# A change to a kernel

A Trainium2 kernel in raw Bass. Each change is traced through the code before it is run; then its result is given, and at the end why.

## The inputs

From the reference program:

~~~python
kernel_name = 'mk_metaformer_d2_conv_nhwc768_r4_4c4161'
~~~

The reference program's inputs, by name, type and shape:

~~~text
x: float32 [8, 16, 16, 192]
L0_conv_qkv_w: float32 [576, 192]
L0_conv_qkv_b: float32 [576]
L0_conv_proj_w: float32 [192, 192]
L0_conv_proj_b: float32 [192]
L0_conv_rel_pos_h: float32 [27, 16]
L0_conv_rel_pos_w: float32 [27, 16]
L0_ffn_in_weight: float32 [768, 192]
L0_ffn_in_bias: float32 [768]
L0_ffn_out_weight: float32 [768, 192]
L1_conv_w1: complex64 [4, 48, 48]
L1_conv_b1: complex64 [4, 48]
L1_conv_w2: complex64 [4, 48, 48]
L1_conv_b2: complex64 [4, 48]
L1_conv_Wb: float32 [192, 192]
L1_conv_bb: float32 [192]
L1_ffn_gate_w: float32 [8, 192]
L1_ffn_w1: float32 [8, 192, 768]
L1_ffn_b1: float32 [8, 768]
L1_ffn_w2: float32 [8, 768, 192]
L1_ffn_b2: float32 [8, 192]
~~~

## The kernel

This version passes the check below. Parts that the changes do not touch are left out, as marked.

~~~python
from contextlib import ExitStack
import concourse.bass as bass
from concourse import mybir
F32 = mybir.dt.float32
BF16 = mybir.dt.bfloat16
I32 = mybir.dt.int32
ALU = mybir.AluOpType
ACT = mybir.ActivationFunctionType
X = mybir.AxisListType.X
ds = bass.ds
P = 128
NIMG = 8
SIDE = 16
TOK = SIDE * SIDE
NTOK = NIMG * TOK
NT = NTOK // P
D = 192
C = 96
WS = 14
WIN = WS * WS
NH = 12
HD = 16
NPAIR = NH // 2
MAINC = WS * SIDE
EDGE = TOK - WIN
PAD0 = P
PAD1 = WIN - PAD0
KBLK = TOK + PAD1
KCOLS = PAD0 + NIMG * KBLK
HALF = 64
KROWS = HALF + 48
AUG = 48
BLK = 48
CPLX = HALF + BLK
HID = 768
HT = HID // P
FREQ = SIDE * (SIDE // 2 + 1)
FT = FREQ // 2
NE = 8
NTILE = 39
CAP = NTOK + P
FREE = NE * CAP
GROUPS = NT // 4
# ... lines 44 to 53 left out
MAX_BANKS = (0, 1, 7)
SCORE_BANKS = (2, 3, 4)
LINKS = 31
EARLY = 9
# ... lines 58 to 65 left out
def metaformer(nc, a, out):
    with ExitStack() as ctx:
        def sb(name, shape, dt=F32, stack=ctx):
            return stack.enter_context(nc.sbuf_tensor(name, shape, dt))
        def sem(name):
            return ctx.enter_context(nc.semaphore(name))
        def dram(name, shape, dt=F32):
            return nc.dram_tensor(name, shape, dt, kind="Internal").ap()
        ps = ctx.enter_context(nc.psum_tensor("ps", [P, 8, 512], F32))
        q_d = [dram(f"q_d{k}", (D, NTOK), dt) for k, dt in enumerate((F32, BF16))]
        k_d = [dram(f"k_d{k}", (D, KCOLS), dt) for k, dt in enumerate((F32, BF16))]
        rel_d = [[dram(f"rel{r}_d{k}", (NH * WS, NTOK), dt) for r in "hw"] for k, dt in enumerate((F32, BF16))]
        o_d = dram("o_d", (D, NTOK))
        xs_d = dram("xs_d", (FREE + P, DX))
        x = sb("x", [P, NT, D])
        ident = sb("ident", [P, P])
        stat = sb("stat", [P, NT, 6])
        mv = sb("mv", [P, NT, 2])
        rstd = sb("rstd", [P, NT])
# ... lines 85 to 89 left out
        qa = sb("qa", [KROWS, 2, NTOK], stack=att)
        qb = sb("qb", [KROWS, 2, NTOK], BF16, stack=att)
        ka = sb("ka", [KROWS, 2, KCOLS], stack=att)
        kb = sb("kb", [KROWS, 2, KCOLS], BF16, stack=att)
        negm = sb("negm", [P, 2, 32], stack=att)
        nege = sb("nege", [P, 2, 8], stack=att)
        mrow = sb("mrow", [16, 2, WIN], stack=att)
        erow = sb("erow", [8, 2, P], stack=att)
        pre = ExitStack()
        qt = sb("qt", [P, 2, NTOK], stack=pre)
        lowq = sb("lowq", [P, 2, NTOK], BF16, stack=pre)
# ... lines 101 to 106 left out
        rel8 = sb("rel8", [P, 2, WS, 8 * WS], stack=pre)
        rel4 = sb("rel4", [P, 2, WS, 4 * WS], stack=pre)
        rels = sb("rels", [8 * WS, 2, NTOK], stack=pre)
        xt1 = sb("xt1", [P, NIMG, 2, KBLK], stack=pre)
# ... lines 111 to 113 left out
        pt = sb("pt", [98, 8, 2 * WIN], stack=att)
# ... lines 115 to 120 left out
        def memory(offset, end):
            pos = [offset]
            def place(name, shape, dt=F32):
                t = nc.alloc_sbuf_tensor_at(name, shape, dt, offset=pos[0])
                size = 4
                for n in shape[1:]:
# ... lines 127 to 148 left out
        idft = up("idft", [FT, 2, 2, TOK])
# ... lines 150 to 152 left out
        xnp = up("xnp", [P, 4, 4, HALF])
# ... lines 154 to 171 left out
        places = down("places", [P, NT])
# ... lines 173 to 189 left out
        add_wait = down("add_wait_i", [P, 40], I32)
        wrow = down("wrow", [P, 2])
        rows3 = down("rows3", [P, 4, DX])
        carry4 = down("carry4", [1, 1])
        xtm = down("xtm", [C, 2, 512])
        xst = down("xst", [P, 2, 2, P])
# ... lines 196 to 204 stand in the diff
                 "n_stat n_aggr n_var n_sd n_inv g_n g_t g_xt g_ps gchain g_exp g_both g_col g_rank g_run g_slot g_tab sc0 sc1 "
                 "tchain free_in res_out0 res_out1 "
                 "xs_in0 xs_in1 xs_in2 xs_in3 e_t e_xt e_wc e_h e_g e_y e_yb e_place e_wd e_w e_ys added0 added1")
        s = {n: sem(n) for n in names.split()}
        from_one = ("o_ok t_exp pv o_out res t4 f_ps "
                    "a_x a_y2 a_out e_ys").split()
        block = ctx.enter_context(nc.Block())
        def rel_done(eng, r):
            eng.wait_ge(s[("relh_ok", "relw_ok")[r % 2]], (8, 5, 16, 11)[r])
        def keys_stored(eng):
# ... lines 215 to 220 stand in the diff
        def rel_copies(eng, copy, r):
            kind = r % 2
            out_ = rels[:, kind, :].rearrange("p (b t) -> p b t", b=NIMG)
            for j in range(4):
                eng.wait_ge(s["rel_ps"], 4 * r + j + 1)
                bank = ps[0:8 * WS, REL_BANKS[r][j], :]
                if kind == 0:
# ... lines 228 to 233 left out
                else:
                    cols = bank.rearrange("p (r b h) -> p r b h", r=4, b=NIMG)
                    full = out_[:, :, 0:MAINC].rearrange("p b (h w) -> p w b h", w=WS)
                    if j < 3:
                        copy(full[:, 4 * j:4 * j + 4], cols, "relw_ok")
                    else:
                        copy(full[:, 12:14], cols[:, 0:2], "relw_ok")
                        copy(out_[:, :, MAINC:].rearrange("p b (h w) -> p w b h", w=2), cols[:, 2:4], "relw_ok")
        def last_rel_copies(eng, copy, r):
            kind = r % 2
            eng.wait_ge(s[f"rel_out{kind}"], 32)
            for j in range(4):
                jj, g = j // 2, j % 2
                out_ = rels[0:4 * WS, kind, g * NTOK // 2:(g + 1) * NTOK // 2].rearrange("p (b t) -> p b t", b=4)
                eng.wait_ge(s["rel_ps"], 4 * r + j + 1)
                bank = ps[0:4 * WS, REL_BANKS[r][j], :]
                if kind == 0:
# ... lines 251 to 254 left out
                    copy(out_[:, :, MAINC + 16 * jj:MAINC + 16 * (jj + 1)].rearrange("p b (r w) -> p r b w", r=8),
                         rows[:, :, n:HALF].rearrange("p r (b w) -> p r b w", b=4), "relh_ok")
                else:
                    cols = bank.rearrange("p (r b h) -> p r b h", r=8, b=4)
                    full = out_[:, :, 0:MAINC].rearrange("p b (h w) -> p w b h", w=WS)
                    if jj == 0:
                        copy(full[:, 0:8], cols, "relw_ok")
                    else:
                        copy(full[:, 8:14], cols[:, 0:6], "relw_ok")
                        copy(out_[:, :, MAINC:].rearrange("p b (h w) -> p w b h", w=2), cols[:, 6:8], "relw_ok")
        def key_cols(b):
            return PAD0 + b * KBLK
        def head(e):
            return slice(e * HALF, e * HALF + AUG)
        def gate_bank(group):
            return 6 if group == GROUPS - 1 else 0
        def rank_bank(group):
            return 7 if group == GROUPS - 1 else 5
        @block.sync
        def _(sp):
            for name in from_one:
                sp.sem_inc(s[name], 1)
# ... lines 277 to 291 stand in the diff
                sp.dma_start(k_d[low][P:D, 0:PAD0], pad[0:HALF, 1, :]).then_inc(s["kp_out"], 16)
            for i in range(NIMG):
                u = i % 2
                cols = slice(PAD0 + i * KBLK, PAD0 + (i + 1) * KBLK)
                sp.wait_ge(s["k1_low"], 2 * i + 2)
                for low, src in enumerate((kst, lowk)):
                    sp.dma_start(k_d[low][0:P, cols], src[:, u, 0, :]).then_inc(s[f"k1_out{u}"], 16)
                    sp.dma_start(k_d[low][P:D, cols], src[last_heads(i, True), u, 1, :]).then_inc(s[f"k1_out{u}"], 16)
            sp.dma_start(xs_d[FREE:, :], a["free_rows"]).then_inc(s["free_in"], 16)
            def store_rels(r):
                kind, rows = r % 2, (slice(0, 8 * WS), slice(8 * WS, 12 * WS))[r // 2]
                n = rows.stop - rows.start
                rel_done(sp, r)
                sp.dma_start(rel_d[0][kind][rows, :], rels[0:n, kind, :]).then_inc(s[f"rel_out{kind}"], 16)
                sp.wait_ge(s[f"low_ok{r}"], 1)
                sp.dma_start(rel_d[1][kind][rows, :], lowr[0:n, kind, :]).then_inc(s[f"rel_out{kind}"], 16)
            def load_pair(p, n, low, queries_keys=True, positions=True):
                Q, K = (qb, kb) if low else (qa, ka)
                for e in range(2):
                    r = e * HALF
                    sq = s[("lb" if low else "lf") + str(n)]
                    if queries_keys:
                        sp.dma_start(Q[r:r + HD, n, :], q_d[low][ds(HD * e + 2 * HD * p, HD), :]).then_inc(sq, 16)
                        sp.dma_start(K[r:r + HD, n, :], k_d[low][ds(HD * e + 2 * HD * p, HD), :]).then_inc(sq, 16)
                    if positions:
                        for kind in range(2):
                            sp.dma_start(Q[r + HD + WS * kind:r + HD + WS * (kind + 1), n, :],
                                         rel_d[low][kind][ds(WS * e + 2 * WS * p, WS), :]).then_inc(sq, 16)
            def max_rows(p, n):
                sp.wait_ge(s["m_row_ok"], 2 * p + 2)
                for e in range(2):
                    r = e * HALF + AUG - 1
                    row = qa[r:r + 1, n, :].rearrange("o (b t) -> o b t", b=NIMG)[:, :, 0:WIN]
                    sp.dma_start(row, mrow[8 * e:8 * e + 8, n, :]).then_inc(s["m_in"], 16)
                    row = qa[r:r + 1, n, :].rearrange("o (bp par t) -> o bp par t", bp=NIMG // 2, par=2)
                    sp.dma_start(row[:, :, :, WIN:],
# ... lines 328 to 336 stand in the diff
                    first = e * HALF + HD + WS * kind
                    sp.dma_start(qb[first:first + WS, 0, :], lowr[WS * e:WS * e + WS, kind, :]
                                 ).then_inc(s["lb0"], 16)
            store_rels(0)
# ... lines 341 to 348 stand in the diff
            load_pair(1, 1, 0)
            load_pair(2, 0, 1)
            for k in range(2):
                sp.wait_ge(s[f"rel_out{k}"], 64)
            def store_outputs(p, to_dram):
                sp.wait_ge(s["o_ok"], 1 + 2 * p + 2)
                for par in range(2):
                    for e in range(2):
                        r = HALF * par + 32 * e
                        src = ot[r:r + HD, :, :].rearrange("p k t -> p (k t)").rearrange("p (bp t) -> p bp t", bp=4)
                        if to_dram:
                            dst = o_d[HD * e + 2 * HD * p:HD * e + 2 * HD * p + HD, :]
                        else:
                            first = HD * e + 2 * HD * p - C
                            dst = ao[first:first + HD, 1, :]
                        dst = dst.rearrange("p (bp t) -> p bp t", bp=4)
                        sp.dma_start(dst[:, :, TOK * par:TOK * par + TOK], src).then_inc(s["o_out"], 16)
            for p in range(NPAIR - 1):
                n = p % 2
                if p > 0:
                    sp.wait_ge(s["t_ps"], 20 * p)
                    load_pair(p + 1, 1 - n, 0)
                    store_outputs(p - 1, True)
                max_rows(p + 1, 1 - n)
                if p + 3 < NPAIR:
                    sp.wait_ge(s["m_ps"], 20 * (p + 1) + 20)
                    load_pair(p + 3, 1 - n, 1)
# ... lines 376 to 379 left out
            for k in range(2):
                sp.wait_ge(s["o_ok"], 1 + 2 * (NPAIR - 1) + k + 1)
                for par in range(2):
                    for e in range(2):
                        r = HALF * par + 32 * e
                        rows = slice(C - 2 * HD + HD * e, C - HD + HD * e)
                        dst = ao[rows, 1, 4 * TOK * k:4 * TOK * (k + 1)].rearrange("p (q par t) -> p q par t", q=2, par=2)
# ... lines 387 to 394 left out
            sp.dma_start(ab2[:], a["ab2"].broadcast_to([FT, 4 * C])).then_inc(s["moe_in"], 16)
# ... lines 396 to 398 left out
            sp.dma_start(b2e[:].rearrange("p e d -> p (e d)"), a["b2e"].broadcast_to([P, NE * D])).then_inc(s["w3_in"], 16)
            for e in range(NE):
                sp.dma_start(xs_d[e * CAP:(e + 1) * CAP, :].rearrange("(t p) d -> p t d", p=P),
                             a["free_rows"].unsqueeze(1).broadcast_to([P, CAP // P, DX])).then_inc(s["free_in"], 16)
            sp.dma_start(out[NT], a["free_rows"][:, 0:D]).then_inc(s["res_out0"], 16)
            def store_residual(group):
                sp.wait_ge(s["res"], 1 + NT + 2 * group + 2)
# ... lines 406 to 409 left out
            def load_rows(j, b, first=None):
                if first is None:
                    first = first_slot_of(j)
                sp.dma_start(xs[:, b, :], xs_d[ds(first, P), :]).then_inc(s[f"xs_in{b}"], 16)
# ... lines 414 to 416 left out
            sp.wait_ge(s["sc0"], 16 * NT)
# ... lines 418 to 425 left out
            first = first_slot_of(EARLY)
            sp.wait_ge(s["sc1"], 16 * NT)
            sp.wait_ge(s["e_ys"], 1 + EARLY - XB + 1)
            load_rows(EARLY, EARLY % XB, first)
# ... lines 430 to 439 left out
                load_rows(j, j % XB)
        @block.gpsimd
        def _(pool):
            done = [0]
            def alone(ins):
                ins.then_inc(s["zero_ok"], 1)
# ... lines 446 to 477 stand in the diff
                        vp[0:rows, nbuf, lo:hi, :, 0:HD],
                        v_all[0:rows, lo:hi, ds(p * 32, 32)].rearrange("p k (e d) -> p k e d", e=2),
                        bv[0:rows, ds(p * 32, 32)].rearrange("p (e d) -> p e d", e=2).unsqueeze(1).broadcast_to(
                            [rows, hi - lo, 2, HD]), ALU.add
                    ).then_inc(s["v_pair"], 1)
                    pool.wait_ge(s["v_pair"], p * 2 + (1 if lo == 0 else 2))
            for r in (2, 3):
                rel_done(pool, r)
                pool.wait_ge(s["lb0"], 128)
# ... lines 487 to 489 left out
            pool.wait_ge(s["v1_ok"], 2 * NIMG)
            values(0, 0)
            values(1, 1)
            lates = [0]
            def late_op(ins):
                ins.then_inc(s["ones_ok"], 1)
# ... lines 496 to 502 stand in the diff
            late_op(nc.gpsimd.memset(xnp[:, :, :, BLK:], 1.0))
            nc.gpsimd.dma_start(wproj[0:C], a["wproj"][0:C]).then_inc(s["w2_in"], 16)
            nc.gpsimd.dma_start(wproj[C:C + 1], a["wproj"][C:C + 1]).then_inc(s["w2_in"], 16)
            for dst, name in ((wb, "wb"), (win, "win"), (wout, "wout"), (dft, "dft"), (idft, "idft"), (ab1, "ab1")):
                nc.gpsimd.dma_start(dst[:], a[name]).then_inc(s["w2_in"], 16)
            nc.gpsimd.dma_start(aw1[:], a["aw1"]).then_inc(s["w2_in"], 16)
            nc.gpsimd.dma_start(aw2[:], a["aw2"]).then_inc(s["w2_in"], 16)
            pool.wait_ge(s["w2_in"], 16 * 10)
            late_op(nc.gpsimd.tensor_scalar(aw1[HALF:P, :, 0:BLK], aw1[HALF:P, :, 0:BLK], -1.0, None, ALU.mult))
            late_op(nc.gpsimd.tensor_scalar(aw2[HALF:CPLX, :, 0:BLK], aw2[HALF:CPLX, :, 0:BLK], -1.0, None, ALU.mult))
# ... lines 513 to 533 left out
            for j in range(NTILE):
# ... lines 535 to 540 left out
                if j >= 3:
                    first = pool.value_load(add_wait[0:1, j:j + 1], min_val=16, max_val=16 * NTILE)
                pool.wait_ge(s["e_ys"], 1 + j + 1)
                if j >= 3:
                    pool.wait_ge(s[f"added{1 - u}"], first)
# ... lines 546 to 558 left out
        def _(act):
            def copy(dst, src, done):
                nc.scalar.activation(dst, src, ACT.Copy).then_inc(s[done], 1)
# ... lines 562 to 568 left out
            def deviation(lo, hi):
                parts[0] += 1
                act.wait_ge(s["var_ok"], parts[0])
                nc.scalar.activation(rstd[:, lo:hi], rstd[:, lo:hi], ACT.Sqrt).then_inc(s["sd_ok"], 1)
            deviation(0, 4)
            def turned_image(i):
                act.wait_ge(s["t1"], i + 1)
                if i == NIMG - 1:
                    act.wait_ge(s["rel_ok"], 4)
                copy(xt1[:, i, :, 0:TOK], ps[:, i % 2, :].rearrange("p (c t) -> p c t", c=2), "xt1_ok")
            def queries(i):
                cols = slice(i * TOK, (i + 1) * TOK)
                rows = last_heads(i)
                act.wait_ge(s["q1_ps"], i + 1)
                nc.scalar.activation(qt[:, 0, cols], ps[:, 2 + 3 * (i % 2), 0:TOK], ACT.Identity, bias=bqk[:, 0:1]
                                     ).then_inc(s["q1_ok"], 1)
                act.wait_ge(s["b1_ps"], i + 1)
                nc.scalar.activation(qt[rows, 1, cols], ps[rows, 3 + 3 * (i % 2), 0:TOK], ACT.Identity,
                                     bias=bqk[rows, 1:2]).then_inc(s["q1_ok"], 1)
                act.wait_ge(s["q1_ok"], 2 * i + 2)
                copy(lowq[:, 0, cols], qt[:, 0, cols], "q1_low")
# ... lines 590 to 600 stand in the diff
                copy(v_all[:, 2 * NIMG + i, :], ps[:, LAST_VALUE_BANK, 0:D], "v1_ok")
                copy(v_all[0:98, 2 * i:2 * i + 2, :], ps[0:98, a_:b_ + 1, 0:D], "v1_ok")
            image_values(0)
            rel_copies(act, copy, 1)
            for i in range(1, 6):
                image_values(i)
            last_rel_copies(act, copy, 3)
            def exps(p, n, more):
                for tu in range(20):
# ... lines 610 to 612 left out
                    if tu < 4:
                        dst, src = pte[:, tu % 2, tu // 2, :], ps[:, SCORE_BANKS[tu % 3], 0:NIMG * EDGE]
                    else:
                        dst, src = pt[:, (tu - 4) % 8, :], ps[0:98, SCORE_BANKS[tu % 3], 0:2 * WIN]
                    nc.scalar.activation(dst, src, ACT.Exp).then_inc(s["t_exp"], 1)
            def turn_max(p, n):
                act.wait_ge(s["m_turned"], p + 1)
                nc.scalar.activation(mrow[:, n, :], ps[0:16, MAX_BANKS[2], 0:WIN], ACT.Copy).then_inc(s["m_row_ok"], 1)
# ... lines 621 to 645 left out
            def spectrum(it, chunks=(0, 1)):
                for c in chunks:
                    for part in range(2):
                        act.wait_ge(s["a_x"], 1 + it * 4 + 2 * c + part + 1)
                        rows = slice(HALF * part, HALF * part + HALF)
                        for e in range(2):
                            copy(xf[rows, 2 * c + e, :], ps[HALF * e:HALF * e + HALF, 2 + 2 * c + part, 0:2 * FREQ], "a_xf")
# ... lines 653 to 679 left out
            deviation(0, NT // 2)
            turned_hidden(0)
            deviation(NT // 2, NT)
# ... lines 683 to 688 left out
            deviation(0, NT - 4)
            deviation(NT - 4, NT)
# ... lines 691 to 727 left out
        def _(dve):
# ... lines 729 to 731 left out
            def normal(dst, t):
                return nc.vector.tensor_scalar(dst, x[:, ds(t, 1), :], mvf[:, ds(t * 2, 1)], rstd[:, ds(t, 1)],
                                               ALU.subtract, ALU.mult)
            parts, aggrs = [0], [0]
            def variances(n, lo, hi, eps):
                dve.wait_ge(s["stat_ok"], NT * (n - 1) + hi)
                for t in range(lo, hi):
                    nc.vector.bn_aggr(mv[:, t, :], stat[:, t, :]).then_inc(s["aggr_ok"], 1)
                aggrs[0] += hi - lo
                dve.wait_ge(s["aggr_ok"], aggrs[0])
                nc.vector.tensor_scalar(rstd[:, lo:hi], mv[:, lo:hi, 1], eps, None, ALU.add).then_inc(s["var_ok"], 1)
            def inv_std(lo, hi):
                parts[0] += 1
                dve.wait_ge(s["sd_ok"], parts[0])
                nc.vector.reciprocal(rstd[:, lo:hi], rstd[:, lo:hi]).then_inc(s["rstd_ok"], 1)
                dve.wait_ge(s["rstd_ok"], parts[0])
            nc.vector.memset(spare[:], 1.0).then_inc(s["spare_ok"], 1)
            def first_stats(j):
# ... lines 750 to 755 stand in the diff
            def normal_image(u, t):
                for k in range(2):
                    normal(xn1[:, u, k:k + 1, :], t + k).then_inc(s["n1"], 1)
            normal_image(0, 0)
# ... lines 760 to 765 stand in the diff
                nc.vector.tensor_copy(kpad[:, q, :], bias.broadcast_to([P, PAD0])).then_inc(s["pad_ok"], 1)
                nc.vector.tensor_copy(lowp[:, q, :], bias.broadcast_to([P, PAD0])).then_inc(s["pad_ok"], 1)
# ... lines 768 to 778 stand in the diff
                if i >= 2:
                    dve.wait_ge(s[f"k1_out{u}"], 64 * (i // 2))
                nc.vector.tensor_scalar(kst[:, u, 0, 0:TOK], ps[:, 4 + 3 * u, 0:TOK], bqk[:, 2:3], HD ** -0.5,
                                        ALU.add, ALU.mult).then_inc(s["k1_ok"], 1)
                dve.wait_ge(s["b1_ps"], i + 1)
                nc.vector.tensor_scalar(kst[rows, u, 1, 0:TOK], ps[rows, 3 + 3 * u, 0:TOK], bqk[rows, 3:4], HD ** -0.5,
                                        ALU.add, ALU.mult).then_inc(s["k1_ok"], 1)
                dve.wait_ge(s["k1_ok"], 2 * i + 2)
                nc.vector.tensor_copy(lowk[:, u, 0, 0:TOK], kst[:, u, 0, 0:TOK]).then_inc(s["k1_low"], 1)
                nc.vector.tensor_copy(lowk[rows, u, 1, 0:TOK], kst[rows, u, 1, 0:TOK]).then_inc(s["k1_low"], 1)
            for i in range(NIMG):
                if i + 2 < NIMG:
# ... lines 791 to 796 stand in the diff
            for r in range(2):
                rel_done(dve, r)
                copy(lowr[:, r, :], rels[:, r, :], f"low_ok{r}")
            def maxima(p, n, mu):
                dve.wait_ge(s["m_ps"], 20 * p + mu + 1)
                if mu < 16:
                    e, b = mu % 2, mu // 2
                    dst = negm[0:98, n, 8 * e + b:8 * e + b + 17:16]
                    src = ps[0:98, MAX_BANKS[mu % 3], 0:2 * WIN].rearrange("p (q k) -> p q k", q=2)
                else:
                    e, hb = mu % 2, (mu - 16) // 2
                    dst = nege[:, n, 4 * e + 2 * hb:4 * e + 2 * hb + 2]
                    src = ps[:, MAX_BANKS[mu % 3], :].rearrange("p (q k) -> p q k", q=2)
                nc.vector.tensor_reduce(dst, src, X, ALU.max, negate=True).then_inc(s["m_red"], 1)
            def by_block(t):
                return t.rearrange("p (b c) -> p b c", c=32)
            def sums_out(p, k, step):
# ... lines 814 to 820 left out
                elif step == 2:
                    dve.wait_ge(s["o_rec"], done + 1)
                    nc.vector.tensor_tensor(by_block(onr[:])[:, :, 0:HD], by_block(ott[:])[:, :, 0:HD],
                                            rinv[:].unsqueeze(2).broadcast_to([P, 16, HD]), ALU.mult
# ... lines 825 to 830 left out
            def pair(p, n):
                first = p == 0
                for mu in range(MAX_AHEAD, 20):
                    step = mu - MAX_AHEAD - INVERT_AT
                    if 0 <= step < 4 and not first:
# ... lines 836 to 873 left out
            def block_normals(n):
                for k in range(4):
                    t = n * 4 + k
                    nc.vector.tensor_scalar(xnp[:, k, :, 0:BLK], x[:, t, :].rearrange("p (n d) -> p n d", n=4),
                                            mvf[:, 2 * t:2 * t + 1], rstd[:, t:t + 1], ALU.subtract, ALU.mult
# ... lines 879 to 884 left out
            variances(2, 0, NT // 2, 1e-5)
            projected(range(4, 6))
            inv_std(0, NT // 2)
            normals(0)
            projected(range(6, 8))
            variances(2, NT // 2, NT, 1e-5)
            inv_std(NT // 2, NT)
# ... lines 892 to 895 left out
            with dve.Fori(0, GROUPS - 1) as it:
                dve.wait_ge(s["t4"], 1 + it + 1)
                normals(it + 1)
                residual("f_ps", NT // 2, it)
            variances(3, 0, NT - 4, 1e-6)
            inv_std(0, NT - 4)
            block_normals(0)
            residual("f_ps", NT // 2, GROUPS - 1)
            variances(3, NT - 4, NT, 1e-6)
            inv_std(NT - 4, NT)
# ... lines 906 to 916 left out
            def per8(v):
                return v.unsqueeze(2).broadcast_to([P, 4, NE])
# ... lines 919 to 922 left out
            def mixed(it):
                for k in range(2):
                    dve.wait_ge(s["a_out"], 1 + it * 2 + k + 1)
                    onto_residual(it * 4 + 2 * k, 6 + k, NT + it * 2 + k, 2 * k)
# ... lines 927 to 932 left out
            def token_rows(group):
# ... lines 934 to 936 left out
                for k in range(4):
                    nc.vector.tensor_scalar(rows[group][:, k:k + 1, 0:D], x[:, ds(group * 4 + k, 1), :], mv4[:, k, 0:1],
                                            rstd4[:, k:k + 1], ALU.subtract, ALU.mult).then_inc(s["g_n"], 1)
# ... lines 940 to 946 left out
            def chosen(group, it=None):
# ... lines 948 to 950 left out
                link(group, tt(g["prob"][:], g["exp"][:], per8(v4["rsum"][:]), ALU.mult))
                def pick(p_, m, k_, one):
                    link(group, red(v4[m][:], g[p_][:], X, ALU.max))
                    link(group, tt(g["eq"][:], g[p_][:], per8(v4[m][:]), ALU.is_equal))
                    link(group, tt(g["t"][:], g["eq"][:], rev[:], ALU.mult))
# ... lines 956 to 960 left out
                link(group, nc.vector.scalar_tensor_tensor(g["rest"][:], g["one1"][:], -2.0, g["prob"][:],
                                                           ALU.mult, ALU.add))
                pick("rest", "m2", "k2", "one2")
                tt(g["both"][:], g["one1"][:], g["one2"][:], ALU.add).then_inc(s["g_both"], 1)
            def shares(group):
# ... lines 966 to 968 left out
                link(group, tt(v4["w1"][:], v4["m1"][:], v4["rden"][:], ALU.mult))
                link(group, tt(v4["w2"][:], v4["m2"][:], v4["rden"][:], ALU.mult))
# ... lines 971 to 973 left out
            def slots(group):
# ... lines 975 to 977 left out
                link(group, nc.vector.tensor_tensor_scan(flat(g["cum"]), scan0[:].rearrange("p e t -> p (e t)"),
                                                         flat(g["tot"]), 0.0, ALU.mult, ALU.add))
                link(group, tt(flat(g["t"]), flat(g["cum"]), flat(g["tot"]), ALU.subtract))
                link(group, tt(g["slot"][:], by_expert(g["t"]).rearrange("p e t -> p t e"),
                               v8["next"][:].unsqueeze(1).broadcast_to([P, 4, NE]), ALU.add))
                link(group, tt(g["slot"][:], g["slot"][:],
                               ps[:, rank_bank(group), 0:4 * NE].rearrange("p (t e) -> p t e", e=NE), ALU.add))
                for k, one in enumerate(("one1", "one2")):
                    link(group, tt(g["t"][:], g["slot"][:], g[one][:], ALU.mult))
# ... lines 987 to 1058 left out
            def result(j, b, u, adds, e=None):
# ... lines 1060 to 1067 left out
                nc.vector.scalar_tensor_tensor(wrow[:, 0:1], xs[:, b, D + 3:D + 4], tile["rev"][:, ds(j, 1)],
                                               xs[:, b, D + 2:D + 3], ALU.is_equal, ALU.mult).then_inc(s["e_wd"], 1)
# ... lines 1070 to 1072 left out
                nc.vector.tensor_scalar(ys[:, u, :], yb[:], wrow[:, 1:2], None, ALU.mult).then_inc(s["e_ys"], 1)
# ... lines 1074 to 1144 left out
        def _(pe):
# ... lines 1146 to 1150 left out
            def turn_image(i):
                pe.wait_ge(s["n1"], 2 * i + 2)
                if i >= 2:
                    pe.wait_ge(s["xt1_ok"], i - 1)
# ... lines 1155 to 1158 left out
                last.then_inc(s["t1"], 1)
            def halves(q):
                return slice(HALF * q, HALF * q + HALF)
            def project_image(i):
                pe.wait_ge(s["xt1_ok"], i + 1)
                if i >= 2:
                    pe.wait_ge(s["q1_ok"], 2 * (i - 1))
                    pe.wait_ge(s["k1_ok"], 2 * (i - 1))
                bank = 2 + 3 * (i % 2)
                part = HALF * (i >= NIMG // 2)
                xt_ = xt1[:, i, :, 0:TOK]
                queries, both, keys = (ps[:, bank + m, 0:TOK] for m in range(3))
# ... lines 1171 to 1173 left out
                mm(queries, wqkv[halves(0), HALF_QK:HALF_QK + P], xt_[halves(0), 0], start=False, stop=True
                   ).then_inc(s["q1_ps"], 1)
                mm(keys, wqkv[halves(1), HALF_QK:HALF_QK + P], xt_[halves(1), 1], start=False, stop=True
                   ).then_inc(s["k1_ps"], 1)
                mm(both, wqkv[halves(0), HALF_B + part:HALF_B + part + P], xt_[halves(0), 0], start=False, stop=True
                   ).then_inc(s["b1_ps"], 1)
            def image_values(i):
                if i >= 2:
                    pe.wait_ge(s["v1_ok"], 2 * (i - 1))
                banks = VALUE_BANKS[i % 2]
                out_ = [ps[0:98, banks[q], 0:D] for q in range(2)] + [ps[:, LAST_VALUE_BANK, 0:D]]
                cols = [slice(98 * q, 98 * q + 98) for q in range(2)] + [slice(WIN, KBLK)]
                for m, q in enumerate((0, 1, 0)):
                    if m == 2:
                        pe.wait_ge(s["v1_ok"], 2 * i)
                    mm(out_[m], xt1[:, i, 1 - q, cols[m]], wqkv[:, WV + q * D:WV + (q + 1) * D], start=True, stop=False)
                for m, q in enumerate((0, 1, 0)):
                    last = mm(out_[m], xt1[halves(q), i, q, cols[m]], wqkv[halves(q), WV + 2 * D:WV + 3 * D],
                              start=False, stop=True)
                last.then_inc(s["v1_ps"], 1)
# ... lines 1194 to 1201 left out
            pe.wait_ge(s["q1_ok"], 2 * (NIMG - 1))
            pe.wait_ge(s["k1_ok"], 2 * (NIMG - 1))
            image_values(0)
            def relative(r):
                kind = r % 2
                qi = qt[:, 0, :].rearrange("p (b t) -> p b t", b=NIMG)
                for j in range(4):
                    if (r, j) == (0, 3):
                        pe.wait_ge(s["v1_ok"], 2)
                    for q in range(4):
                        i = 4 * j + q
                        table = rel8[:, kind, i % WS, :]
                        dst = ps[0:8 * WS, REL_BANKS[r][j], q * P:(q + 1) * P]
                        if kind == 0:
# ... lines 1216 to 1220 left out
                        else:
                            last = mm(dst, table, qi[:, :, MAINC + i - WS:TOK:2], start=True, stop=True)
                    last.then_inc(s["rel_ps"], 1)
            def last_relative(r):
                kind = r % 2
                for jj in range(2):
                    for q in range(8):
                        i = 8 * jj + q
                        for g in range(2):
                            table = rel4[halves(g), kind, i % WS, :]
                            qi = qt[halves(g), 1, g * NTOK // 2:(g + 1) * NTOK // 2].rearrange("p (b t) -> p b t", b=4)
                            dst = ps[0:4 * WS, REL_BANKS[r][2 * jj + g], q * HALF:(q + 1) * HALF]
                            if kind == 0:
                                mm(dst[:, 0:4 * WS], table, qi[:, :, WS * i:WS * i + WS], start=True, stop=True)
                                last = mm(dst[:, 4 * WS:HALF], table, qi[:, :, MAINC + 2 * i:MAINC + 2 * i + 2],
# ... lines 1236 to 1238 left out
                            else:
                                last = mm(dst, table, qi[:, :, MAINC + i - WS:TOK:2], start=True, stop=True)
                            if q == 7:
                                last.then_inc(s["rel_ps"], 1)
            pe.wait_ge(s["rel_ok"], 4)
            pe.wait_ge(s["q1_ok"], 2 * NIMG)
            pe.wait_ge(s["k1_ok"], 2 * NIMG)
# ... lines 1246 to 1251 left out
            def max_unit(p, n, mu):
# ... lines 1253 to 1259 left out
                if mu < 16:
                    e, b = mu % 2, mu // 2
                    for q in range(2):
                        last = mm(ps[0:98, bank, q * WIN:(q + 1) * WIN],
                                  qb[head(e), n, b * TOK + 98 * q:b * TOK + 98 * q + 98],
                                  kb[head(e), n, key_cols(b):key_cols(b) + WIN], start=True, stop=True)
                else:
                    e, hb = mu % 2, (mu - 16) // 2
                    for k in range(4):
                        b = 4 * hb + k
                        par, q = b % 2, k // 2
                        r = slice(HALF * par, HALF * par + HALF)
                        lhs = qb[head(e), n, b * TOK + TOK - HALF:b * TOK + TOK]
                        mm(ps[r, bank, q * 256:q * 256 + P], lhs, kb[head(e), n, 0:P], start=True, stop=True)
                        last = mm(ps[r, bank, q * 256 + P:q * 256 + 256], lhs,
                                  kb[head(e), n, key_cols(b) + WIN:key_cols(b) + KBLK], start=True, stop=True)
# ... lines 1276 to 1283 left out
            def score_units(p, n, j):
                pe.wait_ge(s["t_exp"], 1 + 20 * p + (2 * j - 1 if j else 0))
                banks = [SCORE_BANKS[(2 * j + e) % 3] for e in range(2)]
                if j == 0:
                    for e in range(2):
                        mm(ps[:, banks[e], 0:NIMG * EDGE], ka[head(e), n, 0:PAD0],
                           qa[head(e), n, :].rearrange("p (b t) -> p b t", b=NIMG)[:, :, WIN:], start=True, stop=True
                           ).then_inc(s["t_ps"], 1)
                elif j == 1:
                    for b in range(NIMG):
                        for e in range(2):
                            last = mm(ps[:, banks[e], b * EDGE:(b + 1) * EDGE],
                                      ka[head(e), n, key_cols(b) + WIN:key_cols(b) + KBLK],
                                      qa[head(e), n, b * TOK + WIN:(b + 1) * TOK], start=True, stop=True)
                            if b == NIMG - 1:
                                last.then_inc(s["t_ps"], 1)
                else:
                    b = j - 2
                    for k in range(2):
                        for e in range(2):
                            last = mm(ps[0:98, banks[e], k * WIN:(k + 1) * WIN],
                                      ka[head(e), n, key_cols(b) + 98 * k:key_cols(b) + 98 * k + 98],
                                      qa[head(e), n, b * TOK:b * TOK + WIN], start=True, stop=True)
                            if k == 1:
                                last.then_inc(s["t_ps"], 1)
            def product(p, n, w):
                pe.wait_ge(s["t_exp"], 1 + 20 * p + 4 * w + 4)
                if w == 0:
                    def edge(k, par):
                        return ps[:, 5 + k, :].rearrange("p (q t) -> p q t", q=2)[:, :, WIN:]
                    for k in range(2):
                        for par in range(2):
                            for e in range(2):
                                r = HALF * par + 32 * e
# ... lines 1318 to 1320 left out
                        for q in range(2):
                            for par in range(2):
                                for e in range(2):
                                    r = HALF * par + 32 * e
# ... lines 1325 to 1327 left out
                else:
                    for kt in range(2):
                        for par in range(2):
                            for e in range(2):
                                b = 2 * w - 2 + par
                                k, q = b // 4, b % 4 // 2
                                r = HALF * par + 32 * e
                                last = mm(ps[r:r + 32, 5 + k, q * TOK:q * TOK + WIN], vp[0:98, n, 2 * b + kt, e, :],
                                          pt[:, (2 * b + e) % 8, kt * WIN:(kt + 1) * WIN], start=(kt == 0), stop=(kt == 1))
                last.then_inc(s["pv"], 1)
            def pair(p, n):
                first = p == 0
                for j in range(10):
# ... lines 1341 to 1348 left out
                    if j == 0:
                        if not first:
# ... lines 1351 to 1353 left out
                    score_units(p, n, j)
                    for mu in mus[2:]:
                        max_unit(whose, buf, mu)
                    if j in PRODUCT_AT:
                        if PRODUCT_AT[j] == 0:
                            pe.wait_ge(s["o_tr"], 2 * p)
# ... lines 1360 to 1366 stand in the diff
                if mu in VALUES_AT:
                    image_values(VALUES_AT[mu])
                if mu in LAST_REL_AT:
                    r = LAST_REL_AT[mu]
                    if r == 2:
                        pe.wait_ge(s["v1_ok"], 12)
                    else:
                        rel_done(pe, 2)
                    last_relative(r)
            max_turn(0, 0)
            rel_done(pe, 3)
# ... lines 1378 to 1383 stand in the diff
                pair(p, p % 2)
            product(NPAIR - 1, 1, 4)
            def project(i, bank):
                for k in range(2):
                    last = two(ps[:, bank, k * D:(k + 1) * D], lambda c: ao[:, c, ds(i * TOK + k * P, P)],
                               lambda c: wproj[:, c, :])
# ... lines 1390 to 1409 left out
            def turn_hidden(src):
                for c in range(2):
                    for k in range(4):
                        last = nc.tensor.transpose(ps[:, c, k * P:(k + 1) * P], src[:, k, 64 * c:64 * c + P], ident[:])
                last.then_inc(s["t4"], 1)
            def hidden_layer(it):
                pe.wait_ge(s["xt4_ok"], it * 2 + 2)
                for i in range(HT // 2):
# ... lines 1418 to 1423 left out
                    for q in range(2):
                        half = (HT + i) * P
                        r = slice(64 * q, 64 * q + 64)
                        last = mm(ps[:, banks[q], :], win[r, half:half + P], xh[r, q, :], start=False, stop=True)
                    last.then_inc(s["h_ps"], 1)
                pe.wait_ge(s["res"], 1 + NT // 2 + it * 2)
# ... lines 1430 to 1439 left out
            pe.wait_ge(s["res"], 1 + NT // 2)
# ... lines 1441 to 1472 left out
            def second_layer(it):
                pe.wait_ge(s["xt4_ok"], 2 * GROUPS + it * 2 + 2)
                pe.wait_ge(s["res"], 1 + NT + it * 2)
# ... lines 1476 to 1478 left out
                for k in range(4):
                    i, f = k // 2, k % 2
                    first = i * FREQ + f * FT
                    for n in range(4):
                        last = mm(ps[0:FT, 2 + k, n * C:(n + 1) * C], y1[:, n, first:first + FT], aw2[:, n, :],
# ... lines 1484 to 1558 left out
            def first(j, u, gelus):
# ... lines 1560 to 1568 left out
                for m in range(HT):
                    r = slice(64 * (m % 2), 64 * (m % 2) + 64)
# ... lines 1571 to 1606 left out
def constants():
    import numpy as np
    order = window_order()
    h, w = order // SIDE, order % SIDE
    win = (w >= WS) * 1 + (h >= WS) * 2
    kconst = np.zeros((32, KCOLS), np.float32)
    def put(col, kh, kw, pens):
        kconst[kh, col] = 1
# ... lines 1615 to 1617 left out
        kconst[31, col] = 1
# ... lines 1619 to 1630 left out
    qconst = np.zeros((4, NIMG, TOK), np.float32)
    for i in range(3):
        qconst[i][:, win == i + 1] = BIG
    qconst = qconst.reshape(4, NTOK)
# ... lines 1635 to 1673 left out
def packed(w, b):
    import numpy as np
    cols = w.reshape(D, HT, P)
# ... lines 1677 to 1690 left out
def layout(v):
    import numpy as np
    order = window_order()
# ... lines 1694 to 1707 left out
    own = np.arange(P)[:, None] // HD
    own = np.concatenate([own == np.arange(8), own % 4 == np.arange(4)], 1).astype(np.float32)
    arr["rel"] = np.stack([np.concatenate([np.tile(np.concatenate(ts, 1), (8, 1)), own], 1) for ts in tabs], 1)
# ... lines 1711 to 1713 left out
    for n in range(4):
        first = HALF * (n % 2)
# ... lines 1716 to 1724 left out
    for n in range(4):
        for part in range(2):
            first = HALF * part
# ... lines 1728 to 1752 left out
~~~

## The check

Each version is built for the chip and then run in the instruction-level simulator with its race detector on. The run must end, and the outputs must be finite and agree with the reference within bounds. A version can fail by a data race, a semaphore race, a deadlock, NaN or inf, wrong values, a read of memory that it has not written, or a refusal by the build. The simulator fills memory that was never written with NaN and refuses most reads of bytes that still belong to an earlier tile.

## Change 1, to the kernel above

~~~diff
--- before.py
+++ after.py
@@ -196,9 +196,9 @@
         rows = [over_xh("rows0", [P, 4, DX])] + [ht_end(f"rows{k}", [P, 4, DX]) for k in (1, 2)] + [rows3]
         names = ("spare_ok x_in0 x_in1 x_in2 x_in3 ident_in b_in bv_in rel_in rel_ok w1_in wv_in w2_in w3_in "
                  "stat_ok aggr_ok var_ok sd_ok rstd_ok ones_ok zero_ok "
-                 "n1 t1 xt1_ok q1_ps k1_ps b1_ps v1_ps q1_ok k1_ok v1_ok k1_out0 k1_out1 q1_out kp_out "
+                 "n1 t1 xt1_ok q1_ps k1_ps b1_ps v1_ps q1_ok k1_ok v1_ok k1_out0 k1_out1 q1_out q_low_out kp_out "
                  "rel_ps relh_ok relw_ok rel_out0 rel_out1 low_ok0 low_ok1 low_ok2 low_ok3 k1_low q1_low bks_ok pad_ok "
-                 "const_in lb0 lb1 lf0 lf1 v_pair "
+                 "const_in const_late lb0 lb1 lf0 lf1 v_pair "
                  "m_ps m_red m_turned m_row_ok m_in t_ps t_exp pv o_zero o_tr o_rec o_nrm o_ok o_out o_last0 o_last1 "
                  "ao_in p_ps res n4 t4 xt4_ok h_ps h_ok f_ps "
                  "a_x a_xf a_p1 a_y1 a_p2 a_y2 a_out moe_in xz "
@@ -215,6 +215,14 @@
             for k in range(2):
                 eng.wait_ge(s[f"k1_out{k}"], 64 * (NIMG // 2))
             eng.wait_ge(s["kp_out"], 64)
+        def spread(eng, kind):
+            for tables, n, first in ((rel8, 8, WIN), (rel4, 4, WIN + 8)):
+                shape = [P, WS, n, WS]
+                entries = xt1[:, NIMG - 1, kind, 0:WIN].rearrange("p (i k) -> p i k", i=WS)
+                own = xt1[:, NIMG - 1, kind, first:first + n]
+                eng.tensor_tensor(tables[:, kind].rearrange("p i (n k) -> p i n k", n=n),
+                                  entries.unsqueeze(2).broadcast_to(shape),
+                                  own.unsqueeze(1).unsqueeze(3).broadcast_to(shape), ALU.mult).then_inc(s["rel_ok"], 1)
         def last_heads(i, keys=False):
             first = HALF * ((i >= NIMG // 2) != keys)
             return slice(first, first + HALF)
@@ -277,15 +285,18 @@
             def tokens(j):
                 sp.dma_start(x[:, 4 * j:4 * j + 4, :], a["xp"].rearrange("t p d -> p t d")[:, 4 * j:4 * j + 4, :]
                              ).then_inc(s[f"x_in{j}"], 16)
+            sp.dma_start(xt1[:, NIMG - 1, :, 0:WIN + 12], a["rel"]).then_inc(s["rel_in"], 16)
             tokens(0)
             sp.dma_start(ident[:], a["ident"]).then_inc(s["ident_in"], 16)
             sp.dma_start(wqkv[:, 0:WV], a["wqkv"][:, 0:WV]).then_inc(s["w1_in"], 16)
             sp.dma_start(bqk[:, 0:4], a["bqk"]).then_inc(s["b_in"], 16)
-            sp.dma_start(xt1[:, NIMG - 1, :, 0:WIN + 12], a["rel"]).then_inc(s["rel_in"], 16)
             for j in range(1, 4):
                 tokens(j)
             sp.dma_start(wqkv[:, WV:], a["wqkv"][:, WV:]).then_inc(s["wv_in"], 16)
             sp.dma_start(bv[:], a["bv"].broadcast_to([P, D])).then_inc(s["bv_in"], 16)
+            for e in range(2):
+                sp.dma_start(qb[e * HALF + 44:e * HALF + 48, 0, :], a["qconst_low"].bitcast(BF16)).then_inc(s["const_in"], 16)
+                sp.dma_start(kb[e * HALF + 16:e * HALF + 48, 0, :], a["kconst_low"].bitcast(BF16)).then_inc(s["const_in"], 16)
             sp.wait_ge(s["pad_ok"], 8)
             for low, pad in enumerate((kpad, lowp)):
                 sp.dma_start(k_d[low][0:P, 0:PAD0], pad[:, 0, :]).then_inc(s["kp_out"], 16)
@@ -328,9 +339,8 @@
                                  erow[4 * e:4 * e + 4, n, :].rearrange("p (par t) -> p par t", par=2)[:, :, 4:]
                                  ).then_inc(s["m_in"], 16)
             keys_stored(sp)
-            sp.wait_ge(s["q1_out"], 16 * 2 * NIMG)
+            sp.wait_ge(s["q_low_out"], 16 * NIMG)
             load_pair(0, 0, 1, positions=False)
-            load_pair(0, 0, 0, positions=False)
             for kind in range(2):
                 sp.wait_ge(s[f"low_ok{kind}"], 1)
                 for e in range(2):
@@ -341,8 +351,10 @@
             store_rels(1)
             for k in range(2):
                 sp.wait_ge(s[f"rel_out{k}"], 32)
+            sp.wait_ge(s["q1_out"], 48)
+            load_pair(0, 0, 0)
             load_pair(1, 1, 1)
-            load_pair(0, 0, 0, queries_keys=False)
+            sp.wait_ge(s["const_late"], 192)
             max_rows(0, 0)
             store_rels(2)
             store_rels(3)
@@ -446,32 +458,29 @@
                 done[0] += 1
                 pool.wait_ge(s["zero_ok"], done[0])
             alone(nc.gpsimd.memset(xt1[:, :, :, TOK:], 0.0))
+            pool.wait_ge(s["rel_in"], 16)
+            spread(nc.gpsimd, 1)
+            pool.wait_ge(s["rstd_ok"], 2)
             alone(nc.gpsimd.memset(v_all[:, 3 * NIMG, :], 0.0))
             alone(nc.gpsimd.memset(vp[:, :, :, :, HD:], 1.0))
-            pool.wait_ge(s["rel_in"], 16)
-            for kind in range(2):
-                for tables, n, first in ((rel8, 8, WIN), (rel4, 4, WIN + 8)):
-                    shape = [P, WS, n, WS]
-                    entries = xt1[:, NIMG - 1, kind, 0:WIN].rearrange("p (i k) -> p i k", i=WS)
-                    own = xt1[:, NIMG - 1, kind, first:first + n]
-                    nc.gpsimd.tensor_tensor(tables[:, kind].rearrange("p i (n k) -> p i n k", n=n),
-                                            entries.unsqueeze(2).broadcast_to(shape),
-                                            own.unsqueeze(1).unsqueeze(3).broadcast_to(shape), ALU.mult
-                                            ).then_inc(s["rel_ok"], 1)
-            for n in range(2):
-                for e in range(2):
-                    nc.gpsimd.dma_start(qa[e * HALF + 44:e * HALF + 48, n, :], a["qconst"]).then_inc(s["const_in"], 16)
-                    nc.gpsimd.dma_start(ka[e * HALF + 16:e * HALF + 48, n, :], a["kconst"]).then_inc(s["const_in"], 16)
-                    nc.gpsimd.dma_start(qb[e * HALF + 44:e * HALF + 48, n, :], a["qconst_low"].bitcast(BF16)
-                                        ).then_inc(s["const_in"], 16)
-                    nc.gpsimd.dma_start(kb[e * HALF + 16:e * HALF + 48, n, :], a["kconst_low"].bitcast(BF16)
-                                        ).then_inc(s["const_in"], 16)
             for i in range(0, NIMG, 2):
                 cols = slice(i * TOK, (i + 2) * TOK)
                 pool.wait_ge(s["q1_low"], 2 * i + 4)
-                for low, src in enumerate((qt, lowq)):
-                    nc.gpsimd.dma_start(q_d[low][0:P, cols], src[:, 0, cols]).then_inc(s["q1_out"], 16)
-                    nc.gpsimd.dma_start(q_d[low][P:D, cols], src[last_heads(i), 1, cols]).then_inc(s["q1_out"], 16)
+                nc.gpsimd.dma_start(q_d[1][0:P, cols], lowq[:, 0, cols]).then_inc(s["q_low_out"], 16)
+                nc.gpsimd.dma_start(q_d[1][P:D, cols], lowq[last_heads(i), 1, cols]).then_inc(s["q_low_out"], 16)
+            nc.gpsimd.dma_start(q_d[0][0:P, :], qt[:, 0, :]).then_inc(s["q1_out"], 16)
+            for i in (0, NIMG // 2):
+                cols = slice(i * TOK, (i + NIMG // 2) * TOK)
+                nc.gpsimd.dma_start(q_d[0][P:D, cols], qt[last_heads(i), 1, cols]).then_inc(s["q1_out"], 16)
+            for n in range(2):
+                for e in range(2):
+                    nc.gpsimd.dma_start(qa[e * HALF + 44:e * HALF + 48, n, :], a["qconst"]).then_inc(s["const_late"], 16)
+                    nc.gpsimd.dma_start(ka[e * HALF + 16:e * HALF + 48, n, :], a["kconst"]).then_inc(s["const_late"], 16)
+                    if n == 0:
+                        nc.gpsimd.dma_start(qb[e * HALF + 44:e * HALF + 48, 1, :], a["qconst_low"].bitcast(BF16)
+                                            ).then_inc(s["const_late"], 16)
+                        nc.gpsimd.dma_start(kb[e * HALF + 16:e * HALF + 48, 1, :], a["kconst_low"].bitcast(BF16)
+                                            ).then_inc(s["const_late"], 16)
             def values(p, nbuf):
                 for lo, hi, rows in ((0, 2 * NIMG, 98), (2 * NIMG, 3 * NIMG + 1, P)):
                     nc.gpsimd.tensor_tensor(
@@ -496,7 +505,8 @@
                 lates[0] += 1
                 pool.wait_ge(s["ones_ok"], lates[0])
             keys_stored(pool)
-            pool.wait_ge(s["q1_out"], 16 * 2 * NIMG)
+            pool.wait_ge(s["q_low_out"], 16 * NIMG)
+            pool.wait_ge(s["q1_out"], 48)
             for k in range(2):
                 pool.wait_ge(s[f"rel_out{k}"], 64)
             late_op(nc.gpsimd.memset(ao[C:C + 1, :, :], 1.0))
@@ -590,11 +600,13 @@
                 copy(lowq[rows, 1, cols], qt[rows, 1, cols], "q1_low")
             act.wait_ge(s["b_in"], 16)
             turned_image(0)
-            deviation(4, NT)
+            deviation(4, 8)
             for i in range(NIMG):
                 if i + 1 < NIMG:
                     turned_image(i + 1)
                 queries(i)
+                if i == 0:
+                    deviation(8, NT)
             def image_values(i):
                 a_, b_ = VALUE_BANKS[i % 2]
                 act.wait_ge(s["v1_ps"], i + 1)
@@ -750,6 +762,8 @@
                 dve.wait_ge(s[f"x_in{j}"], 16)
                 for t in range(4 * j, 4 * j + 4):
                     stats(t)
+            dve.wait_ge(s["rel_in"], 16)
+            spread(nc.vector, 0)
             first_stats(0)
             variances(1, 0, 4, 1e-6)
             inv_std(0, 4)
@@ -760,6 +774,8 @@
             dve.wait_ge(s["b_in"], 16)
             nc.vector.tensor_scalar(bqk[:, 4:6], bqk[:, 2:4], HD ** -0.5, None, ALU.mult).then_inc(s["bks_ok"], 1)
             normal_image(1, 2)
+            first_stats(1)
+            variances(1, 4, 8, 1e-6)
             dve.wait_ge(s["bks_ok"], 1)
             for q in range(2):
                 bias = bqk[:, 4 + q:5 + q]
@@ -768,11 +784,8 @@
                 for dst in (kst, lowk):
                     nc.vector.tensor_copy(dst[:, :, q, TOK:], bias.unsqueeze(2).broadcast_to([P, 2, PAD1])
                                           ).then_inc(s["pad_ok"], 1)
+            inv_std(4, 8)
             dve.wait_ge(s["pad_ok"], 8)
-            for j in range(1, 4):
-                first_stats(j)
-            variances(1, 4, NT, 1e-6)
-            inv_std(4, NT)
             def keys(i, u):
                 rows = last_heads(i, True)
                 dve.wait_ge(s["k1_ps"], i + 1)
@@ -791,6 +804,11 @@
                     dve.wait_ge(s["t1"], i + 1)
                     normal_image(i % 2, 2 * i + 4)
                 keys(i, i % 2)
+                if i == 0:
+                    for j in range(2, 4):
+                        first_stats(j)
+                    variances(1, 8, NT, 1e-6)
+                    inv_std(8, NT)
             def copy(dst, src, done):
                 nc.vector.tensor_copy(dst, src).then_inc(s[done], 1)
             rel_copies(dve, copy, 0)
@@ -1360,7 +1378,7 @@
                             pe.wait_ge(s["v_pair"], 2 * p + 2)
                         product(p, n, PRODUCT_AT[j])
             rel_done(pe, 0)
-            pe.wait_ge(s["const_in"], 16 * 16)
+            pe.wait_ge(s["const_in"], 64)
             pe.wait_ge(s["lb0"], 128)
             for mu in range(20):
                 max_unit(0, 0, mu)
@@ -1378,6 +1396,7 @@
             for i in (6, 7):
                 image_values(i)
             pe.wait_ge(s["lb1"], 128)
+            pe.wait_ge(s["const_late"], 192)
             for mu in range(MAX_AHEAD):
                 max_unit(1, 1, mu)
             for p in range(NPAIR):
~~~

### Trace

1. The diff hunk by hunk.
- Names: adds `q_low_out` and `const_late`.
- `spread(eng, kind)`: `xt1[:, 7, kind]` into `rel8[:, kind]` and `rel4[:, kind]`, with two `rel_ok` increments per call.
- SP start: the `rel` load goes first; four DMAs put the low constants into `qb` and `kb`, n=0, on `const_in`.
- SP middle: waits `q_low_out`, then `q1_out` 48; a full `load_pair(0, 0, 0)` replaces two half loads; a `const_late` wait precedes `max_rows(0, 0)`.
- Pool start: `spread` for kind 1, a wait on `rstd_ok` 2, regrouped query stores, late constants.
- Pool late: waits renamed.
- ACT: `deviation(4, NT)` becomes (4, 8) and (8, NT).
- DVE: `spread` for kind 0; statistics in three parts.
- PE: `const_in` 64, and `const_late` 192 before the units of pair 1.

2. Names. Both are used with `s[...]` and created by `sem(n)`. The printed lists come to roughly 150 names, below the 256 semaphores that the Trainium skill gives per core, of which some are reserved. Each new one is incremented only by DMAs, in 16s.

3. `spread`: are all four tables written, by legal operands, before use? Pool writes kind 1 and DVE kind 0, disjoint in `rel8` and `rel4`. Two calls give 2+2 = 4 increments. PE waits `rel_ok` 4, as does ACT's `turned_image(7)` before it overwrites `xt1[:, 7]`. Since 4 is the total, no mix of the two engines' increments can meet it early. The operands are fp32 SBUF at partition 0 with three free dims, as the Pool instruction had. Both DVE inputs start in quadrant 0, so the vector page's hang condition on differing quadrants does not apply. Each engine waits `rel_in` 16 first. Pool's `memset(xt1[:, :, :, TOK:])` starts at column 256, while the `rel` load ends at 208.

4. Low constants on SP. Rows 44..47 of each half of `qb` and rows 16..47 of `kb` are written, n=0. `load_pair(0, 0, 1, positions=False)` fills rows 0..15, and the `lowr` DMAs fill `qb` rows 16..43. All are disjoint. Two halves by two DMAs is 4 × 16 = 64, and PE waits `const_in` 64 before `max_unit(0, 0, mu)`. A bitcast is no cast, so a DMA from SP can do it.

5. Late constants. The body runs four times with `qa` and `ka` (8 DMAs), and the n=0 branch adds `qb` and `kb` for n=1 twice (4 DMAs). 12 × 16 = 192, which both waits name. Could the `qconst` write of `qa` row 47 land after `max_rows` writes that row? Row `e * HALF + AUG - 1` is 47, so an overlap exists. `sp.wait_ge(s["const_late"], 192)` stands directly before `max_rows(0, 0)`, and the later `max_rows` calls follow on the same sequencer. PE waits 192 before `max_unit(1, 1, mu)` and before every `pair`, so `ka`, `qa` and the n=1 low copies are covered too.

6. Query stores. The loop i=0, 2, 4, 6 waits `q1_low` 4, 8, 12, 16 and sends two low DMAs each: 8 × 16 = 128 = `16 * NIMG`. After i=6, `q1_low` 16 means every `lowq` copy, and hence every `qt` write behind its `q1_ok` wait, is finished. The fp32 stores then read all of `qt[:, 0, :]`, and `last_heads(0)` = 0:64 for columns 0..1023, `last_heads(4)` = 64:128 for 1024..2047. `queries` writes those same rows for images 0..3 and 4..7. Three DMAs give 48. No part of `q_d` is left unwritten.

7. Loads on SP. Does any load read `q_d` or `rel_d` too early? The low load follows `keys_stored` and `q_low_out` 128. `load_pair(0, 0, 0)` follows `rel_out` 32 on both kinds and `q1_out` 48. Its 2 × (2+2) DMAs bring `lf0` to 128, the old sum of the two half loads. `lb0` is 4+4 DMAs = 128. `load_pair(1, 1, 1)` reads rel rows 28..55 of the 112 already stored. Later loads of `q_d[0]` issue after the same wait.

8. Pool's late waits on the `qt` and `lowq` stores. Pool's late operations wait `q_low_out` 128 and `q1_out` 48, replacing the single old wait, so both stores have finished reading before them.

9. Statistics. DVE: `first_stats(0)`, variances 0..3 (`stat_ok` 4, `aggr_ok` 4), `inv_std`; images 0 and 1 from tiles 0..3; `first_stats(1)`, variances 4..7 (`stat_ok` 8, `aggr_ok` 8), `inv_std(4, 8)` waiting `sd_ok` 2. In the loop, i=0 normalises tiles 4 and 5, runs `keys(0, 0)`, then handles tiles 8..15 (`stat_ok` 16, `aggr_ok` 16, `sd_ok` 3). i=1 needs tiles 6 and 7, i=2 tiles 8 and 9, i=5 tiles 14 and 15: each is ready. ACT makes three matching `deviation` calls with `var_ok` 1, 2, 3. Later `variances` use `NT * (n - 1) + hi` on `stat_ok`, whose total is unchanged, and the other counters are relative.

10. Can ACT and DVE block each other? ACT reaches `deviation(8, NT)` after `turned_image(1)` and `queries(0)`. These need `t1` 2 and the query projections of image 0, which need n1 4, `xt1_ok` 1 and the weights. DVE reaches variances 8..15 after `keys(0, 0)`, which needs PE only. PE needs nothing from tiles 8 onward for image 0: even `turn_image(2)` needs only n1 6, issued before `keys(0, 0)`, and `xt1_ok` 1. PE's driving loop is left out, but `keys(0, 0)` already preceded the normalisation of image 3 before. `deviation(4, 8)` follows `turned_image(0)`, which needs only tiles 0 and 1. No cycle appears.

11. Pool's `rstd_ok` 2 wait. It comes from `inv_std(4, 8)`, which needs DVE, ACT and the turn of image 0. Pool's kind-1 tables and the `xt1` memset precede it. The `v_all` row 24 and `vp` memsets follow it and complete under `alone` before any `values`; ACT writes `v_all` slots 0..23 only. Any `zero_ok` wait in the left-out lines cannot be judged.

12. Pads. `pad_ok` collects 2 × 4 = 8 as before. The DVE wait for 8 moves behind `inv_std(4, 8)` but still stands before `keys`. SP's new DMAs precede its `pad_ok` wait and wait on nothing.

13. Weighing. The riskiest new access is the late `qconst` write to `qa` row 47 against `max_rows`, and `sp.wait_ge(s["const_late"], 192)` closes it. Next is the three-part statistics handshake, which has no cycle. Counts, rows and waits agree everywhere that is printed, so a pass is forecast. The remaining doubt is in left-out waits on `zero_ok` or `q1_out`.

Verdict before the run: it passes the check (chance of passing: 86 in 100).

### Result

The version passed the check. It also gave the right result on a Trainium2 chip.

## Why change 1 passed

A near version failed with a data race:

~~~text
RaceCondition: Single-core race (core 0)
WRITE(qa) without proper synchronization with prior op WRITE(qa) that updates const_late to 16, but this WRITE only waited on const_late >= 0. Both are SDMA packets (numbered per (queue, engine) ring, over the whole run, in the order their producers registered them): prior is packets on SWDGE queue 0 (qPoolDynamic) engines 0,1,2,3 (#11 on engine 0); current is packets on HWDGE queue of SP (qSPDynamicHW) engines 0,1,2,3,4,5,6,7 (#79 on engine 0): different DMA queues, and nothing but a waited semaphore orders packets across queues. Remedy: wait the earlier DMA's semaphore before issuing the lat [cut]
[cut]
~~~

From that version to this one:

~~~diff
--- before.py
+++ after.py
@@ -355,4 +355,5 @@
             load_pair(0, 0, 0)
             load_pair(1, 1, 1)
+            sp.wait_ge(s["const_late"], 192)
             max_rows(0, 0)
             store_rels(2)
~~~

The change moves the write of the `qa` constants off the old `const_in` count and to a later place on Pool's DMA queue, where it already was: `nc.gpsimd.dma_start(qa[e * HALF + 44:e * HALF + 48, n, :], a["qconst"])`, counted on `const_late`. That write covers rows 44 to 47 of each half. `max_rows` later writes row `e * HALF + AUG - 1`, which is row 47, from SP's queue. The two overlap, and which lands last decides whether row 47 holds the constant or the maxima.

The line that keeps it right is `sp.wait_ge(s["const_late"], 192)`, directly before `max_rows(0, 0)`. Twelve DMAs of 16 make 192, the full count.

The near version lacks only that line. Its message names a prior write of `qa` from `qPoolDynamic` on four engines that takes `const_late` to 16, which is the first late DMA (four rows). It also names an SP write on eight engines that waited for `const_late >= 0`. That second write is likely the first `max_rows` DMA, whose source is the eight rows of `mrow`; the message does not print its source line.

The rule is in the message and in the Trainium skill's page on DMA engines: between different DMA queues, issue order does not order one DMA's write after another's; a waited completion semaphore does. The PE waits for 192 also, but only after `max_turn(0, 0)`, too late to hold back `max_rows(0, 0)` on SP: the message shows that SP's write had waited only for `const_late >= 0`. The passing run and the chip run agree with this.

The trace in hindsight. The forecast was right. Step 5 decided it: it found the overlap on row 47, counted 192, and named SP's wait, and the near version's race confirms that reasoning. Step 13 rightly ranked this access as the riskiest.

Step 2 is false in one number: "The printed lists come to roughly 150 names". The printed list, with `q_low_out` and `const_late`, holds 130, still below the 256 on the core, of which some are reserved, so its conclusion stands.

The other counts hold on recount: `rel_ok` 4, `const_in` 64, `q_low_out` 128, `q1_out` 48, `lb0` and `lf0` 128, `pad_ok` 8. Step 10 rested partly on PE's left-out driving loop, and steps 11 and 13 left unseen waits open; the pass, and the right result on the chip, settle those for this version.

To carry over. When DMAs that fill constants move to a later place in the program and a new semaphore, list every later DMA on another queue that writes any of the same rows, and check that its issuing engine waits for the full new count before issuing; a wait on the consumer's engine orders the two writes only where the issuing engine in turn waits on something that comes after it.
